# A change to a kernel

A Trainium2 kernel in raw Bass. Each change is traced through the code before it is run; then its result is given, and at the end why.

## The inputs

From the reference program:

~~~python
kernel_name = 'mk_seq_preln_d2_jaxref_r8_4d438c'
~~~

The reference program's inputs, by name, type and shape:

~~~text
L0_attn_query: float32 [8, 256, 256]
L0_attn_key: float32 [2, 256, 256]
L0_attn_value: float32 [2, 256, 256]
L0_attn_Wqkv: float32 [768, 256]
L0_attn_Wproj: float32 [256, 256]
L0_attn_bproj: float32 [256]
L0_ffn_select_weight: float32 [8, 256, 8]
L0_ffn_select_mean_diff: float32 [8, 256]
L0_ffn_imp_center: float32 [8]
L0_ffn_imp_slope: float32 [8]
L0_ffn_lora_update: float32 [8, 256, 8]
L0_ffn_lora_degen: float32 [8, 256, 8]
L0_ffn_bias_w: float32 [8, 256]
L0_ffn_debias_w: float32 [8, 256]
L1_attn_Wq: float32 [16, 256, 16]
L1_attn_bq: float32 [16, 16]
L1_attn_Wk: float32 [4, 256, 16]
L1_attn_bk: float32 [4, 16]
L1_attn_Wv: float32 [4, 256, 16]
L1_attn_bv: float32 [4, 16]
L1_ffn_router_w: float32 [32, 256]
L1_ffn_expert_bias: float32 [32]
L1_ffn_gate_w: float32 [32, 128, 256]
L1_ffn_up_w: float32 [32, 128, 256]
L1_ffn_down_w: float32 [32, 256, 128]
L1_ffn_shared_gate_w: float32 [128, 256]
L1_ffn_shared_up_w: float32 [128, 256]
L1_ffn_shared_down_w: float32 [256, 128]
~~~

## The kernel

This version passes the check below. Parts that the changes do not touch are left out, as marked.

~~~python
from contextlib import ExitStack
import numpy as np
import concourse.bass as bass
from concourse import mybir
ALU = mybir.AluOpType
ACT = mybir.ActivationFunctionType
AX = mybir.AxisListType
F32 = mybir.dt.float32
BF16 = mybir.dt.bfloat16
I32 = mybir.dt.int32
U32 = mybir.dt.uint32
P = 128
SEQS, SEQ, D = 8, 256, 256
TOKENS = SEQS * SEQ
# ... lines 15 to 21 left out
CS = SEQS // CHUNKS
# ... lines 23 to 34 left out
EXPERTS, INNER, TOPK = 32, 128, 4
# ... lines 36 to 41 left out
EW = 2 * KD * INNER + D
# ... lines 43 to 50 left out
    for c in range(CHUNKS):
        jobs += [(c, "Q0"), (c, "Q1"), (c, "K0"), (c, "K1")]
        if c + 1 < CHUNKS:
            jobs += [(c + 1, "T0"), (c + 1, "T1")]
        jobs += [(c, "V0"), (c, "V1")]
    return jobs
JOBS0 = front_jobs()
SPLIT0 = [j for j in JOBS0 if j[1][0] in "QK"]
WAVE = "ABCDEFGH"
TICKS = CHUNKS + len(WAVE) - 1
def wave(tick, order):
    return [(stage, tick - WAVE.index(stage)) for stage in order if 0 <= tick - WAVE.index(stage) < CHUNKS]
STAGE_JOBS = {"F": ("DN0", "DN1"), "B": ("OP0", "OP1"), "H": ("Q0", "Q1", "K0", "V0"), "D": ("SL0", "SL1"),
              "A": ("TA0", "TA1"), "E": ("TM0",), "G": ("TG0", "TG1"), "C": ("TC0", "TC1")}
JOBS1 = [(c, kind) for tick in range(TICKS) for stage, c in wave(tick, "FBHDAEGC") for kind in STAGE_JOBS[stage]]
JOBS1.insert(len(STAGE_JOBS["A"]), (0, "CN0"))
SPLIT1 = [j for j in JOBS1 if j[1][0] in "QK"]
NORM_STAGES = [at for tick in range(TICKS) for at in wave(tick, "FB")]
def turned_upto(job):
    return len([j for j in JOBS1[:job + 1] if j[1][0] == "T"])
def done_upto(job):
    return len([j for j in JOBS1[:job + 1] if j[1][0] != "T"])
PAIRS = (
    [[(qt, h, 2, SEQ) for qt in range(QT)] for h in range(0, HEADS, 2)],
    [[(0, h + 4 * i, 4, P) for i in range(2)] for h in range(0, HEADS, 8)]
    + [[(1, h + 2 * i, 2, SEQ) for i in range(2)] for h in range(0, HEADS, 4)],
)
LEAD = (5, 4)
TURN_MAX, COPY_MAX, TURN = 8, 9, 5
def pairs_at(layer, i):
    count = len(PAIRS[layer])
    first = count + LEAD[layer]
    steps = range(first + i * count // HEADS, first + (i + 1) * count // HEADS)
    return [divmod(k, count) for k in steps if k < SEQS * count]
def first_pairs(layer):
# ... lines 86 to 93 stand in the diff
def ring_uses(layer):
    uses = [("m", 0, 0)]
    for b in range(SEQS):
        for h in range(HEADS):
            uses.append(("s", b, h))
            if b and h == TURN:
                uses += [("t", b - 1, q) for q in range(QT)]
            if b + 1 < SEQS and h == TURN_MAX:
                uses.append(("m", b + 1, 0))
            if layer and h == RANKS_AT:
                uses += [("k", j, 0) for j in ended(b - 2)]
            if layer and b and h == ROWS_AT:
                uses.append(("x", b - 1, 0))
            if layer and h == LOGITS_AT:
# ... lines 108 to 115 stand in the diff
def before_job(job, kinds):
    return len([j for j in JOBS0[:job] if j[1][0] in kinds])
def heads_of_kv(layer, h):
    return h if layer == 0 else h // (HEADS // GROUPS)
def two_block_kernel(nc, x_in, wqkv0, wproj, bproj, wffn, debias, wdown, center, slope,
                     wqkv1, bq1, bk1, bv1, router, ebias, wexp_in, out):
    ctx = ExitStack()
    with ctx:
        def sb(name, shape, dt=F32):
            return ctx.enter_context(nc.sbuf_tensor(name, shape, dt))
        def sem(name):
            return ctx.enter_context(nc.semaphore(name))
        def cut(whole, start, size, shape=None, **axes):
            part = whole[:, start:start + size]
            return part.rearrange(shape, **axes) if shape else part
        STACK_C = HEADS * CHUNK
        X_AT, ONE_AT, LAND = 0, TILES * D, 3 * STACK_C
        NORMS_AT, SPLITS_AT = LAND, LAND + TILES * D
        RING_AT_F = CHUNKS * STACK_C
        CTX_AT = RING_AT_F + P_RING * 2 * SEQ
        V_AT = CTX_AT + TILES * D
        END_AT = V_AT + TILES * HEADS * VW
        V1_AT = CTX_AT + TILES * XW
        arena = sb("arena", [P, END_AT])
        x = cut(arena, X_AT, TILES * D, "p (t d) -> p t d", t=TILES)
        x_first = cut(arena, LAND, TILES * D, "p (t d) -> p t d", t=TILES)
        HALF_PARTS, RESTS_SIZE = SLOTS // 2 * PARTS * CHUNK // 2, RESTS * CHUNK
        def part_slots(ats):
            return [cut(arena, at + i * PARTS * CHUNK // 2, PARTS * CHUNK // 2).bitcast(BF16).rearrange(
                "p (a t) -> p a t", a=PARTS) for at in ats for i in range(SLOTS // 2)]
        parts0 = part_slots((RING_AT_F, LAND + TILES * D))
        rest0 = cut(arena, RING_AT_F + HALF_PARTS, RESTS_SIZE, "p (s t) -> p s t", s=RESTS)
        xn0 = cut(arena, RING_AT_F + HALF_PARTS + RESTS_SIZE, CT * D, "p (t d) -> p t d", t=CT)
        xnT0 = cut(arena, RING_AT_F + HALF_PARTS + RESTS_SIZE + CT * D, 2 * KD * CHUNK,
                   "p (b k t) -> p b k t", b=2, k=KD)
        xn1 = [cut(arena, NORMS_AT + i * CT * D, CT * D, "p (t d) -> p t d", t=CT) for i in range(3)]
        xn2 = [cut(arena, NORMS_AT + (3 + i) * CT * D, CT * D, "p (t d) -> p t d", t=CT) for i in range(2)]
        turned = [cut(arena, NORMS_AT + (5 + i) * CT * D, KD * CHUNK, "p (k t) -> p k t", k=KD) for i in range(3)]
        ctxT, x1T, x2T = turned
        xnT4 = cut(arena, SPLITS_AT, KD * TOKENS, "p (k t) -> p k t", k=KD)
# ... lines 156 to 175 left out
        slob = sb("slob", [P, NSEL])
        ident = sb("ident", [P, P])
        identb = sb("identb", [P, P], BF16)
        ones = sb("ones", [P, P])
        mask_s = sb("mask_s", [P, P], BF16)
        mask_t = sb("mask_t", [P, P], BF16)
        iota8 = sb("iota8", [P, NSEL])
        products = sb("products", [P, KD * FW])
        prod = cut(products, 0, KD * FW, "p (k f) -> p k f", k=KD)
        constb = sb("constb", [P, FW])
        stack = "p (h t) -> p h t"
        qs0 = [cut(arena, c * STACK_C, STACK_C // 2).bitcast(BF16).rearrange(stack, h=HEADS)[0:ROWS]
               for c in range(CHUNKS)]
        ks0 = [cut(arena, c * STACK_C + STACK_C // 2, STACK_C // 2).bitcast(BF16).rearrange(stack, h=HEADS)[0:ROWS]
               for c in range(CHUNKS)]
        qs1 = [cut(arena, ONE_AT + c * STACK_C // 2, STACK_C // 2).bitcast(BF16).rearrange(stack, h=HEADS)[0:ROWS]
               for c in range(CHUNKS)]
        KS1_AT, KS1_C = ONE_AT + CHUNKS * STACK_C // 2, GROUPS * CHUNK // 2
        ks1 = [cut(arena, KS1_AT + c * KS1_C, KS1_C).bitcast(BF16).rearrange(stack, h=GROUPS)[0:ROWS]
               for c in range(CHUNKS)]
        qs, ks = (qs0, qs1), (ks0, ks1)
        v = [cut(arena, V_AT, TILES * HEADS * VW, "p (t h w) -> p t h w", t=TILES, h=HEADS),
             cut(arena, V1_AT, TILES * GROUPS * VW, "p (t h w) -> p t h w", t=TILES, h=GROUPS)]
        PARTS_AT = NORMS_AT + 8 * CT * D
        parts = part_slots((PARTS_AT, PARTS_AT + HALF_PARTS + RESTS_SIZE))
        rest = cut(arena, PARTS_AT + HALF_PARTS, RESTS_SIZE, "p (s t) -> p s t", s=RESTS)
        junk = xn2[1]
        te = TILES * EXPERTS
        tile_expert = "p (t e) -> p t e"
        xn4 = cut(arena, CTX_AT, TILES * XW, "p (t d) -> p t d", t=TILES)
        exps = cut(arena, RING_AT_F, P_RING * 2 * SEQ)
        P_WIDTH = (2 * SEQ, SEQ + P)
        p_ring = [cut(exps, 0, P_RING * width, "p (r t) -> p r t", r=P_RING) for width in P_WIDTH]
        work = cut(exps, 0, TILES * TOPK * EXPERTS, "p (t k e) -> p t k e", t=TILES, k=TOPK)
        SMALL = ONE_AT + (EXPERTS - 2) * EW
        most = max(size for _, size in BATCHES) * QT * EXPERTS
        lg, soft, ex, ln = (cut(arena, SMALL + i * most, most, tile_expert, t=most // EXPERTS) for i in range(4))
        sbi = cut(arena, SMALL + 2 * most, most, tile_expert, t=most // EXPERTS)
        slots_e = cut(arena, SMALL + 3 * most, most, tile_expert, t=most // EXPERTS)
        grow = cut(arena, SMALL + 4 * most, most, tile_expert, t=most // EXPERTS)
        part = cut(arena, SMALL + 4 * most, most * TOPK, "p (t k e) -> p t k e", t=most // EXPERTS, k=TOPK)
        pvs_all = sb("pvs", [P, 4 * XW])
        mx = [sb(f"mx{i}", [P, QT, HEADS]) for i in range(2)]
        neg = sb("neg", [P, QT, 2, HEADS], BF16)
        negT = sb("negT", [2 * HEADS, SEQ], BF16)
        rec = sb("rec", [P, QT, HEADS])
        ROW_AT = V1_AT + TILES * GROUPS * VW
        GATE = CT * (FW + NSEL * SELW + MW)
        rowbuf = cut(arena, ROW_AT, QT * D + 2 * GATE)
        pvs = cut(pvs_all, 0, ROUNDS * SEQ, "p (g q) -> p g q", g=ROUNDS)
        att = cut(rowbuf, 0, QT * D, "p (q d) -> p q d", q=QT)
        ctx_rows = cut(arena, CTX_AT, TILES * D, "p (t d) -> p t d", t=TILES)
        ctx0 = cut(arena, CTX_AT, TILES * D, "p (j q h d) -> p j q h d", j=SEQS, q=QT, h=HEADS)
        st = sb("st", [P, TILES, 6])
        mv = sb("mv", [P, TILES, 2])
        var = sb("var", [P, TILES])
        sd = sb("sd", [P, TILES])
        rstd = sb("rstd", [P, TILES])
        nmean = sb("nmean", [P, TILES])
        shift = sb("shift", [P, TILES])
        mhalf = sb("mhalf", [P, CT])
        g, sq, mm = ([cut(rowbuf, QT * D + i * GATE + at, CT * size, "p (t f) -> p t f", t=CT) for i in range(2)]
                     for at, size in ((0, FW), (CT * FW, NSEL * SELW), (CT * (FW + NSEL * SELW), MW)))
        xx, top, least, keep = ([sb(f"{name}{i}", [P, CT]) for i in range(2)] for name in ("xx", "top", "least", "keep"))
        sc = [[sb(f"sc{n}_{i}", [P, CT, NSEL]) for i in range(4)] for n in range(2)]
        PICK_F = ROW_AT + QT * D
        pick = cut(arena, PICK_F, TILES * TOPK * EXPERTS, "p (t k e) -> p t k e", t=TILES, k=TOPK)
        sco = cut(arena, PICK_F + TOPK * te, te, tile_expert, t=TILES)
        trash = cut(arena, PICK_F + TOPK * te + te, BLOCKS)
        sg, su, se, sh = (cut(attn_w, i * CHUNK, CHUNK) for i in range(4))
        wsh = cut(exps, P_RING * P_WIDTH[1], EW)
        tagb, pad, valid = (cut(exps, 4 * CHUNK + i * BLOCKS, BLOCKS) for i in range(3))
        after = cut(arena, SMALL, EXPERTS * EXPERTS, "p (e f) -> p e f", e=EXPERTS)
        experts = cut(arena, ONE_AT, EXPERTS * EW)
        mT = [cut(pvs_all, i * CHUNK, CHUNK)[0:MW, :] for i in range(2)]
        xb = cut(pvs_all, 0, 4 * XW, "p (b d) -> p b d", b=4)
        wr = sb("wr", [P, KD, EXPERTS])
# ... lines 253 to 263 left out
        before = sb("before", [P, P], BF16)
# ... lines 265 to 269 left out
        chosen = cut(products, 0, te // 2).bitcast(BF16).rearrange(tile_expert, t=TILES)
# ... lines 271 to 276 left out
        yg = cut(arena, ONE_AT, TILES * TOPK * D, "p (t k d) -> p t k d", t=TILES, k=TOPK)
# ... lines 278 to 344 left out
        soft_exp = sem("soft_exp")
        soft_ready = sem("soft_ready")
        soft_added = sem("soft_added")
        root_ready = sem("root_ready")
        slots_read = sem("slots_read")
# ... lines 350 to 359 left out
        ranks_ready = sem("ranks_ready")
# ... lines 361 to 423 left out
        def wait_maxima(eng, n, b):
            if n == 0:
                eng.wait_ge(neg_by_pool, (b + 1) * 32)
            elif b < POOL_NEGS:
                eng.wait_ge(neg_by_pool, (SEQS + b + 1) * 32)
# ... lines 429 to 436 left out
        def root_of(eng, step, j):
            first, size = BATCHES[j]
# ... lines 439 to 451 left out
        def _(sp):
# ... lines 453 to 460 left out
            def place_ones(c):
                rows = cut(arena, c * STACK_C + STACK_C // 2, STACK_C // 2)
# ... lines 463 to 519 left out
            for b in range(SEQS):
# ... lines 521 to 533 left out
            sp.wait_ge(divided[1], SEQS * QT)
# ... lines 535 to 566 left out
        def _(pool):
# ... lines 568 to 602 left out
            for b in range(SEQS):
# ... lines 604 to 608 left out
            pool.wait_ge(divided[0], SEQS * QT)
# ... lines 610 to 629 left out
                for stage, c in wave(tick, "FBH"):
                    if stage == "H":
                        low(c)
                    else:
                        scale(stage, c)
            stack_maxima(1, 0)
            pool.iota(iota_p[:, :], [[0, 1]], base=0, channel_multiplier=1,
                      allow_small_or_imprecise_dtypes=True).then_inc(tables_made, 1)
            pool.iota(tok4[:, :, :].rearrange("p t k -> p (t k)"), [[P * TOPK, TILES], [1, TOPK]], base=0,
                      channel_multiplier=TOPK, allow_small_or_imprecise_dtypes=True).then_inc(tables_made, 1)
            pool.iota(trash, [[P, BLOCKS]], base=TOKENS * TOPK, channel_multiplier=1,
                      allow_small_or_imprecise_dtypes=True).then_inc(tables_made, 1)
            def scale_rows(b):
                at = slice(b * QT, (b + 1) * QT)
                pool.wait_ge(rows_var, b + 1)
                pool.tensor_tensor(rstd[:, at], var[:, at], mhalf[:, 0:QT], ALU.pow).then_inc(rows_root, 1)
                pool.wait_ge(rows_root, b + 1)
                pool.tensor_tensor(shift[:, at], nmean[:, at], rstd[:, at], ALU.mult).then_inc(rows_scaled, 1)
            def scatter(j, start, end):
                pool.wait_ge(slots_ready, j + 1)
                for n in range(start, end):
                    t, k = divmod(BATCHES[j][0] * QT * TOPK + n, TOPK)
                    pool.indirect_dma_start(xs, bass.IndirectOffsetOnAxis(ap=slot[:, t, k:k + 1], axis=0),
                                            xn4[:, t, :], None).then_inc(scattered, 16)
            for b in range(POOL_MASKS):
                for h in range(HEADS):
                    i = b * HEADS + h
                    diagonal = p_ring[1][:, i % P_RING, :].rearrange("p (a q) -> p a q", a=3)[:, 0:3:2, :]
                    pool.wait_ge(exp_ready[1], i + 1)
                    pool.affine_select(out=diagonal, in_=diagonal, compare_op=ALU.is_ge, fill=0.0, base=0,
                                       pattern=[[0, 2], [1, P]], channel_multiplier=-1).then_inc(exp_masked, 1)
                    if b and h == NORMS[0] - 1:
                        scale_rows(b - 1)
                    if h == COPY_MAX and b + 1 < POOL_NEGS:
                        stack_maxima(1, b + 1)
# ... lines 665 to 683 stand in the diff
                    pool.wait_ge(dest_ready, 4 * i + j + 1)
                    pool.wait_ge(yb_copied, 4 * i + j + 1)
                    pool.wait_ge(block_passed, 4 * i + j + 1)
                    pool.tensor_tensor(spare[:, :], mhalf[:, 0:1], mhalf[:, 0:1], ALU.mult).then_inc(block_passed, 1)
                    pool.indirect_dma_start(ys, bass.IndirectOffsetOnAxis(ap=goes[:, j:j + 1], axis=0),
                                            yb[j], None).then_inc(y_stored[j], 16)
        @block.scalar
        def _(act):
            def front():
                def middle(j):
                    i = j % SLOTS
                    job = JOBS0.index(SPLIT0[j])
                    act.wait_ge(front_done, before_job(job + 1, "QKV"))
                    act.activation(parts0[i][:, 1, :], rest0[:, j % RESTS, :], ACT.Copy).then_inc(mid_ready[0], 1)
                def deviation(c):
                    at = slice(c * CT, (c + 1) * CT)
                    act.wait_ge(var_ready[0], c + 1)
                    act.activation(sd[:, at], var[:, at], ACT.Sqrt).then_inc(sd_ready, 1)
                deviation(0)
                deviation(1)
                for job, (c, kind) in enumerate(JOBS0):
                    src = bank[job % JOB_BANKS]
                    if kind == "V1" and c + 2 < CHUNKS:
                        deviation(c + 2)
                    if kind[0] == "T":
                        act.wait_ge(job_ready[0], job + 1)
                        act.activation(xnT0[:, c % 2, int(kind[1]), :], src, ACT.Copy).then_inc(front_turned, 1)
                    elif kind[0] in "QK":
                        j = SPLIT0.index((c, kind))
                        i = j % SLOTS
                        if j >= SLOTS:
                            wait_saved(act, 0, [j - SLOTS])
                        act.wait_ge(job_ready[0], job + 1)
                        act.activation(parts0[i][:, 0, :], src, ACT.Copy).then_inc(hi_ready[0], 1)
                        if j % 4:
# ... lines 719 to 792 left out
            def shared_tanh(c):
                act.wait_ge(sgu_clipped, c + 1)
                act.activation(se, sg, ACT.Tanh, scale=0.5).then_inc(stanh_ready, 1)
            def soften(j):
                n = BATCHES[j][1] * QT
# ... lines 798 to 801 left out
            def attention(n):
                copy_maxima(n, 0)
                for b in range(SEQS):
                    for s in range(HEADS):
# ... lines 806 to 811 left out
                        if s == COPY_MAX and b + 1 < SEQS:
                            copy_maxima(n, b + 1)
                        if s % ROUND == 3 and i >= ROUND:
                            copy_sums(n, i // ROUND - 1)
                        if n and b and s in NORMS:
                            normalize_row(b - 1, NORMS.index(s))
                        if n and b and s == ROWS_AT:
                            copy_rows(b - 1)
                        if n and s == SOFT_AT:
                            for j in ended(b - 1):
                                soften(j)
                        if n and b == SEQS - 1 and s == CLIP_AT + 1:
                            shared_tanh(0)
                copy_sums(n, SEQS * ROUNDS - 1)
            front()
            wait_saved(act, 0, range(len(SPLIT0)))
            attention(0)
            act.wait_ge(weights_loaded, 16 * len(WEIGHTS))
            for tick in range(TICKS):
                for stage, c in wave(tick, "HAEGC"):
                    if stage == "H":
                        high(c)
                    elif stage == "E":
                        turn_copy(c, "TM0", mT[c % 2])
                    else:
                        for k in range(KD):
                            turn_copy(c, f"T{stage}{k}", turned["ACG".index(stage)][:, k, :])
                for stage, c in wave(tick, "FBHDC"):
                    if stage == "F":
                        normalize("F", c, xn2[c % 2], xn2_ready)
                    elif stage == "B":
                        normalize("B", c, xn1[c % 3], xn1_ready)
                    elif stage == "H":
                        middle(c)
                    elif stage == "D":
                        gate_exp(c)
                    else:
# ... lines 849 to 859 stand in the diff
                act.wait_ge(xb_turned, b + 1)
                act.activation(xbT[:, p, :, :].rearrange("p k t -> p (k t)"), bank[p][:, 0:D], ACT.Copy
                               ).then_inc(xbT_copied, 1)
            def gate_tanh(b, p):
                act.wait_ge(gu_clipped, b + 1)
                act.activation(ge[:, p, :], gu[:, p, 0, :], ACT.Tanh, scale=0.5).then_inc(ge_ready, 1)
            def store_y(b, p, q, stored):
                act.wait_ge(y_ready, b + 1)
                if stored is not None:
                    act.wait_ge(y_stored[q], stored)
                act.activation(yb[q], bank[6 + p][:, 0:D], ACT.Copy).then_inc(yb_copied, 1)
            def copy_hidT(b, p, again):
                act.wait_ge(hid_turned, b + 1)
                if again:
                    act.wait_ge(y_ready, b - 1)
                act.activation(hidT[:, p, :], bank[4 + p][:, 0:P], ACT.Copy).then_inc(hidT_copied, 1)
            def act_step(s, p, q, first=8, stored=None):
                if first >= 3:
                    copy_hidT(s - 3, 1 - p, first >= 5)
                copy_xbT(s, p)
                if first >= 4:
                    store_y(s - 4, p, q, stored)
                if first >= 1:
                    gate_tanh(s - 1, 1 - p)
            for s in range(8):
                act_step(s, s % 2, s % 4, s)
            trips = block_trips(act)
            with act.Fori(2, trips) as i:
                for j in range(4):
                    act_step(4 * i + j, j % 2, j, stored=(i - 1) * 16)
            end = trips * 4
            copy_hidT(end - 3, 1, True)
            store_y(end - 4, 0, 0, (trips - 1) * 16)
            gate_tanh(end - 1, 1)
            copy_hidT(end - 2, 0, True)
# ... lines 895 to 903 left out
        def _(pe):
# ... lines 905 to 1119 left out
            def logits(j):
                first, size = BATCHES[j]
# ... lines 1122 to 1130 left out
            def ranks(j):
                first, size = BATCHES[j]
                t0, n = first * QT, size * QT
                wait_ring(1, ("k", j, 0))
                pe.wait_ge(chosen_ready, j + 1)
                dst = st_bank[RING_AT[1]["k", j, 0] % 3]
                pe.matmul(dst[:, 0:n * EXPERTS], before[:, :], chosen[:, t0:t0 + n, :].rearrange("p t e -> p (t e)"),
                          start=True, stop=False, skip_group_check=True)
                for t in range(t0):
                    pe.matmul(dst[:, 0:n * EXPERTS], onesb[:, :],
                              chosen[:, t, :].unsqueeze(1).broadcast_to([P, n, EXPERTS]),
                              start=False, stop=False, skip_group_check=True)
                for t in range(1, n):
                    ins = pe.matmul(dst[:, t * EXPERTS:n * EXPERTS], onesb[:, :],
                                    chosen[:, t0:t0 + n - t, :].rearrange("p t e -> p (t e)"),
                                    start=False, stop=(t == n - 1), skip_group_check=True)
                ins.then_inc(ranks_ready, 1)
# ... lines 1148 to 1152 left out
            def spread():
                pe.wait_ge(values_made, 1)
                for i in range(4):
                    ins = pe.matmul(bank[6][:, i * P:i * P + BLOCKS], vec[:, i:i + 1].broadcast_to([P, P]),
                                    ident[:, 0:BLOCKS], start=True, stop=True)
                ins.then_inc(spread_ready, 1)
            def shared_up(c):
                if c >= 2:
                    pe.wait_ge(sdown_added, 2 * (c - 1))
                else:
                    pe.wait_ge(unit_done[1], SEQS * len(PAIRS[1]))
                for j in range(2):
                    for k in range(KD):
                        at0 = k * 2 * INNER + j * INNER
                        ins = pe.matmul(bank[2 * (c % 2) + j][:, :], wsh[:, at0:at0 + INNER],
                                        xnT4[:, k, c * CHUNK:(c + 1) * CHUNK], start=(k == 0), stop=(k == KD - 1))
                ins.then_inc(sgu_ready, 1)
            def shared_down(c):
                pe.wait_ge(shid_ready, c + 1)
                for j in range(2):
                    for t in range(2):
                        at0 = (2 * j + t) * P
                        ins = pe.matmul(bank[2 * (c % 2) + j][:, t * D:(t + 1) * D], sh[:, at0:at0 + P],
                                        wsh[:, 2 * KD * INNER:EW], start=True, stop=True)
                    ins.then_inc(sdown_ready, 1)
            def attention(n):
# ... lines 1179 to 1184 left out
                            pe.wait_ge(mid_done, done_upto(len(JOBS1)))
                            pe.wait_ge(ones1_made, 1)
                        turn_maxima(n, 0)
                for b in range(SEQS):
                    wait_maxima(pe, n, b)
                    if n == 0:
                        if b // CS + 1 < CHUNKS:
                            pe.wait_ge(ones_placed, (CHUNKS - 1) * 16)
                        else:
                            pe.wait_ge(last_ones, 16)
                    for s in range(HEADS):
                        i = b * HEADS + s
                        scores(n, b, s)
                        if s % ROUND == 2 and i >= ROUND:
                            values(n, i // ROUND - 1)
                        for at in pairs_at(n, i):
                            pair(n, *at)
                        if b > 0 and s == TURN:
                            turn_back(n, b - 1)
                        if s == TURN_MAX and b + 1 < SEQS:
                            turn_maxima(n, b + 1)
                        if n and s == RANKS_AT:
                            for j in ended(b - 2):
                                ranks(j)
                        if n and b and s == ROWS_AT:
                            turn_rows(b - 1)
                        if n and s == LOGITS_AT:
                            for j in ended(b - 1):
                                logits(j)
                        if n and b == SEQS - 1 and s == UP_AT:
                            pe.wait_ge(shared_loaded, 16)
                            shared_up(0)
                        if n and b == SEQS - 1 and s == DOWN_AT:
                            shared_down(0)
                values(n, SEQS * ROUNDS - 1)
# ... lines 1220 to 1235 stand in the diff
            pe.wait_ge(front_done, before_job(len(JOBS0) - JOB_BANKS + 4, "QKV"))
            attention(0)
            pe.wait_ge(divided[0], SEQS * QT)
            for tick in range(TICKS):
                middle(tick)
            pe.wait_ge(mid_turned, turned_upto(len(JOBS1)))
            pe.wait_ge(mid_done, done_upto(len(JOBS1) - 5))
            attention(1)
            pe.wait_ge(experts_loaded, 16 * 9)
            pe.wait_ge(blocks_ready, 1)
            pe.wait_ge(sdown_added, TOKENS // CHUNK * 2)
            def turn_block(i, q):
                p = q % 2
                pe.wait_ge(xb_loaded[q], (i + 1) * 16)
                for k in range(KD):
                    ins = pe.transpose(bank[p][:, k * P:(k + 1) * P], xb[:, q, k * P:(k + 1) * P], ident[:, :])
                ins.then_inc(xb_turned, 1)
            def experts_of(first):
                return nc.values_load_multi_w_load_instructions(
                    eb_i[0:1, bass.ds(first, 8)], engines=[mybir.EngineType.PE], min_val=0, max_val=EXPERTS - 1,
                    skip_runtime_bounds_check_because="the vector engine clamps every entry to the last expert")[1]
            def gate_up(b, e, p):
                pe.wait_ge(xbT_copied, b + 1)
                for k in range(KD):
                    ins = pe.matmul(bank[2 + p][:, 0:2 * INNER], xbT[:, p, k, :],
                                    experts[:, bass.ds(e * EW + k * 2 * INNER, 2 * INNER)],
                                    start=(k == 0), stop=(k == KD - 1))
                ins.then_inc(gu_ready, 1)
            def turn_hidden(b, p):
                pe.wait_ge(hid_ready, b + 1)
                pe.transpose(bank[4 + p][:, 0:P], hid[:, p, :], ident[:, :]).then_inc(hid_turned, 1)
            def down(b, e, p):
                pe.wait_ge(hidT_copied, b + 1)
                pe.matmul(bank[6 + p][:, 0:D], hidT[:, p, :], experts[:, bass.ds(e * EW + 2 * KD * INNER, D)],
                          start=True, stop=True).then_inc(y_ready, 1)
# ... lines 1271 to 1304 left out
        def _(dve):
# ... lines 1306 to 1441 left out
            def shared_clip(c):
                dve.wait_ge(sgu_ready, c + 1)
                if c:
                    dve.wait_ge(stanh_ready, c)
                    dve.wait_ge(shid_ready, c)
                up = 2 * (c % 2)
                dve.tensor_scalar(sg, bank[up][:, :], CLAMP, -CLAMP, ALU.min, ALU.max)
                dve.tensor_scalar(su, bank[up + 1][:, :], CLAMP, -CLAMP, ALU.min, ALU.max).then_inc(sgu_clipped, 1)
            def shared_hidden(c):
                dve.wait_ge(sgu_clipped, c + 1)
                then(dve.scalar_tensor_tensor(out=su, in0=sg, scalar=0.5, in1=su, op0=ALU.mult, op1=ALU.mult))
                dve.wait_ge(stanh_ready, c + 1)
                if c:
                    dve.wait_ge(sdown_ready, 2 * c)
                dve.scalar_tensor_tensor(out=sh, in0=se, scalar=1.0, in1=su, op0=ALU.add, op1=ALU.mult
                                         ).then_inc(shid_ready, 1)
            def shared_add(c):
                for j in range(2):
                    dve.wait_ge(sdown_ready, 2 * c + j + 1)
                    xt = x[:, c * CT + 2 * j:c * CT + 2 * j + 2, :]
                    dve.tensor_tensor(xt, xt, bank[2 * (c % 2) + j][:, :].rearrange("p (t d) -> p t d", t=2), ALU.add
                                      ).then_inc(sdown_added, 1)
# ... lines 1464 to 1494 left out
            def place_blocks():
                dve.wait_ge(spread_ready, 1)
                starts, owners, froms, ends = (bank[6][:, i * P:i * P + BLOCKS] for i in range(4))
                dve.tensor_copy(start_i[:, :], starts[0:1, :])
                dve.tensor_copy(eb_i[:, :], owners[0:1, :])
                dve.tensor_scalar(tagb, owners, TAG, None, ALU.mult)
                then(dve.tensor_scalar(valid, froms, iota_p[:, 0:1], None, ALU.is_le))
                then(dve.scalar_tensor_tensor(out=valid, in0=ends, scalar=iota_p[:, 0:1], in1=valid,
                                              op0=ALU.is_gt, op1=ALU.mult))
                then(dve.scalar_tensor_tensor(out=pad, in0=valid, scalar=0.0, in1=trash, op0=ALU.is_equal, op1=ALU.mult))
                then(dve.tensor_scalar(trips_i[:, 0:1], upto[0:1, EXPERTS - 1:EXPERTS], float(3 - 4 * FEWEST), None, ALU.add))
                dve.tensor_scalar(trips_i[:, 1:2], trips_i[:, 0:1], 2, None, ALU.logical_shift_right).then_inc(blocks_ready, 1)
# ... lines 1507 to 1535 left out
            def read_logits(j):
                n = BATCHES[j][1] * QT
                dve.wait_ge(logits_ready, j + 1)
                src = st_bank[RING_AT[1]["l", j, 0] % 3][:, 0:n * EXPERTS].rearrange("p (t e) -> p t e", t=n)
                step(1, dve.tensor_copy(lg[:, 0:n, :], src))
                dve.scalar_tensor_tensor(out=soft[:, 0:n, :], in0=lg[:, 0:n, :], scalar=-1.0, in1=lg[:, 0:n, :],
                                         op0=ALU.mult, op1=ALU.min).then_inc(logits_read, 1)
            def add_soft(j):
                n = BATCHES[j][1] * QT
# ... lines 1545 to 1549 left out
            def top_four(j):
                first, size = BATCHES[j]
# ... lines 1552 to 1562 left out
            def pick_four(j):
                first, size = BATCHES[j]
# ... lines 1565 to 1576 left out
            def find_slots(j):
                first, size = BATCHES[j]
# ... lines 1579 to 1583 left out
                ins = dve.scalar_tensor_tensor(out=slots_e[:, 0:n, :],
# ... lines 1585 to 1588 left out
                step(1, dve.tensor_tensor(part[:, 0:n, :, :], pick[:, at, :, :],
                                          slots_e[:, 0:n, :].unsqueeze(2).broadcast_to(by_pick), ALU.mult))
                step(1, dve.tensor_reduce(pk[1][:, at, :], part[:, 0:n, :, :], AX.X, ALU.add))
                dve.tensor_copy(slot[:, at, :], pk[1][:, at, :]).then_inc(slots_ready, 1)
            def divide(n, b):
                for qt in range(QT):
                    dve.wait_ge(turned_back[n], b * QT + qt + 1)
                    pv = st_bank[RING_AT[n]["t", b, qt] % 3].rearrange("p (h d) -> p h d", d=32)
                    step(n, dve.reciprocal(rec[:, qt, :], pv[:, :, HD]))
                    if n == 0:
                        for e in range(2):
                            heads = slice(e * SEQS, (e + 1) * SEQS)
                            ins = dve.tensor_tensor(ctx0[:, :, qt, 2 * b + e, :],
                                                    pv[:, heads, 0:HD],
                                                    rec[:, qt, heads].unsqueeze(2).broadcast_to([P, SEQS, HD]),
                                                    ALU.mult)
                    else:
                        ins = dve.tensor_tensor(att[:, qt, :].rearrange("p (h d) -> p h d", d=HD), pv[:, :, 0:HD],
                                                rec[:, qt, :].unsqueeze(2).broadcast_to([P, HEADS, HD]), ALU.mult)
                    ins.then_inc(divided[n], 1)
                if n == 1:
                    dve.wait_ge(divided[1], (b + 1) * QT)
                    xb_ = x[:, b * QT:(b + 1) * QT, :]
                    step(n, dve.tensor_tensor(xb_, xb_, att[:, :, :], ALU.add))
                    row_statistics(b)
            def attention(n):
                for b, k in first_pairs(n):
                    pair(n, b, k)
                for b in range(SEQS):
                    for s in range(HEADS):
                        for at in pairs_at(n, b * HEADS + s):
                            pair(n, *at)
                        if b > 0 and s == TURN:
                            divide(n, b - 1)
                        if n and s == LOGITS_AT:
                            for j in ended(b - 1):
                                read_logits(j)
                        if n and s == SCORES_AT:
                            for j in ended(b - 2):
                                add_soft(j)
                        if n and s == TOP_AT:
                            for j in ended(b - 2):
                                top_four(j)
                        if n and s == PICK_AT:
                            for j in ended(b - 2):
                                pick_four(j)
                        if n and s == SLOTS_AT:
                            for j in ended(b - 2):
                                find_slots(j)
                        if n and b == SEQS - 1 and s == CLIP_AT:
                            shared_clip(0)
                        if n and b == SEQS - 1 and s == HIDDEN_AT:
# ... lines 1641 to 1662 stand in the diff
            dve.wait_ge(weights_loaded, 16 * len(WEIGHTS))
            sel_w = wf[:, :, 0:NSEL * SELW].rearrange("p k (n s) -> p k n s", s=SELW)
            dif_w = wf[:, :, NSEL * SELW:NSEL * SELW + NSEL]
            upd_w = wf[:, :, NSEL * SELW + NSEL:FW].rearrange("p k (n s) -> p k n s", s=LORA)
            for k in range(KD):
                dve.tensor_tensor(prod[:, k, 0:NSEL * SELW].rearrange("p (n s) -> p n s", s=SELW), sel_w[:, k],
                                  dif_w[:, k].unsqueeze(2).broadcast_to([P, NSEL, SELW]), ALU.mult)
                dve.scalar_tensor_tensor(out=prod[:, k, NSEL * SELW:NSEL * SELW + NSEL], in0=dif_w[:, k],
                                         scalar=0.5, in1=dif_w[:, k], op0=ALU.mult, op1=ALU.mult)
                ins = dve.tensor_tensor(prod[:, k, NSEL * SELW + NSEL:FW].rearrange("p (n s) -> p n s", s=LORA),
                                        upd_w[:, k], wdb[:, k].unsqueeze(2).broadcast_to([P, NSEL, LORA]), ALU.mult)
            ins.then_inc(products_made, 1)
            dve.wait_ge(job_ready[1], JOBS1.index((0, "CN0")) + 1)
            dve.tensor_copy(constb[:, :], mid_bank(JOBS1.index((0, "CN0")))[:, 0:FW]).then_inc(mid_done, 1)
            dve.wait_ge(bias_added, 1)
            for tick in range(TICKS):
                for stage, c in wave(tick, "FBHD"):
                    if stage == "F":
                        dve.wait_ge(kept, c + 1)
                        add_pairs(c, ("DN0", "DN1"))
                        statistics(c, "DN1")
                    elif stage == "B":
                        add_pairs(c, ("OP0", "OP1"))
                        statistics(c, "OP1")
                    elif stage == "H":
                        project(c)
                    else:
                        gate_inputs(c)
# ... lines 1691 to 1699 stand in the diff
                dve.wait_ge(gu_ready, b + 1)
                dve.tensor_scalar(gu[:, p, :, :].rearrange("p g i -> p (g i)"), bank[2 + p][:, 0:2 * INNER],
                                  CLAMP, -CLAMP, ALU.min, ALU.max).then_inc(gu_clipped, 1)
            def product(b, p):
                dve.wait_ge(gu_clipped, b + 1)
                dve.scalar_tensor_tensor(out=gu[:, p, 1, :], in0=gu[:, p, 0, :], scalar=0.5, in1=gu[:, p, 1, :],
                                         op0=ALU.mult, op1=ALU.mult).then_inc(hid_step, 1)
            def hidden(b, p, again):
                dve.wait_ge(hid_step, b + 1)
                dve.wait_ge(ge_ready, b + 1)
                if again:
                    dve.wait_ge(hid_turned, b - 1)
                dve.scalar_tensor_tensor(out=hid[:, p, :], in0=ge[:, p, :], scalar=1.0, in1=gu[:, p, 1, :],
                                         op0=ALU.add, op1=ALU.mult).then_inc(hid_ready, 1)
            def read_tags(b, q):
                dve.wait_ge(xb_turned, b + 1)
                dve.tensor_tensor(tag4[:, q, :], xb[:, q, D:XW], tagb[:, bass.ds(b, 1)].broadcast_to([P, TOPK]),
                                  ALU.subtract).then_inc(dest_read, 1)
            def find_nearest(b, q):
                dve.wait_ge(dest_read, b + 1)
                dve.tensor_reduce(near[:, q:q + 1], tag4[:, q, :], AX.X, ALU.min, apply_absolute_value=True
                                  ).then_inc(dest_near, 1)
            def find_rows(b, q, stored):
                dve.wait_ge(dest_near, b + 1)
                if stored is not None:
                    dve.wait_ge(y_stored[q], stored)
                dve.scalar_tensor_tensor(out=goes[:, q:q + 1], in0=near[:, q:q + 1], scalar=float(TOKENS * TOPK - 1),
                                         in1=pad[:, bass.ds(b, 1)], op0=ALU.min, op1=ALU.max).then_inc(dest_ready, 1)
            def dve_step_moe(s, p, q, first=8, stored=None):
                clip(s - 1, 1 - p)
                product(s - 1, 1 - p)
                read_tags(s - 1, (q - 1) % 4)
                if first >= 4:
                    find_nearest(s - 4, q)
                hidden(s - 1, 1 - p, first >= 3)
# ... lines 1735 to 1790 left out
def kernel(**inputs):
# ... lines 1792 to 1803 left out
    return r.results[0]["out"].reshape(SEQS, SEQ, D)
~~~

## The check

Each version is built for the chip and then run in the instruction-level simulator with its race detector on. The run must end, and the outputs must be finite and agree with the reference within bounds. A version can fail by a data race, a semaphore race, a deadlock, NaN or inf, wrong values, a read of memory that it has not written, or a refusal by the build. The simulator fills memory that was never written with NaN and refuses most reads of bytes that still belong to an earlier tile.

## Change 1, to the kernel above

~~~diff
--- before.py
+++ after.py
@@ -86,8 +86,8 @@
     count = len(PAIRS[layer])
     return [divmod(k, count) for k in range(count + LEAD[layer])]
 POOL_NEGS, POOL_MASKS = 4, 4
-UP_AT, CLIP_AT, HIDDEN_AT, DOWN_AT, ADD_AT = 1, 2, 6, 8, 12
-BATCHES = ((0, 2), (2, 2), (4, 2), (6, 1), (7, 1))
+UP_AT, CLIP_AT, HIDDEN_AT, DOWN_AT, ADD_AT = 1, 2, 6, 11, 14
+BATCHES = ((0, 2), (2, 2), (4, 1), (5, 1), (6, 1), (7, 1))
 NORMS, ROWS_AT, LOGITS_AT, SOFT_AT, SCORES_AT, TOP_AT, PICK_AT, RANKS_AT, SLOTS_AT = (8, 10), 12, 14, 15, 1, 3, 8, 10, 11
 def ended(b):
     return [j for j, (first, size) in enumerate(BATCHES) if first + size - 1 == b]
@@ -108,8 +108,8 @@
                 uses += [("l", j, 0) for j in ended(b - 1)]
     uses += [("t", SEQS - 1, q) for q in range(QT)]
     if layer:
-        uses += [("k", j, 0) for j in ended(SEQS - 2)] + [("x", SEQS - 1, 0)]
-        uses += [(kind, j, 0) for kind in "lk" for j in ended(SEQS - 1)]
+        uses += [("x", SEQS - 1, 0)] + [("l", j, 0) for j in ended(SEQS - 1)]
+        uses += [("k", j, 0) for b in (SEQS - 2, SEQS - 1) for j in ended(b)]
     return uses
 RING_USES = [ring_uses(layer) for layer in range(2)]
 RING_AT = [{use: n for n, use in enumerate(uses)} for uses in RING_USES]
@@ -665,19 +665,19 @@
             pool.wait_ge(xs_cleared, 16)
             scatter(0, 0, 5)
             scale_rows(3)
-            scatter(0, 5, 13)
+            scatter(0, 5, 16)
             scale_rows(4)
-            scatter(0, 13, 16)
-            scatter(1, 0, 5)
+            scatter(1, 0, 8)
             scale_rows(5)
-            scatter(1, 5, 13)
+            scatter(1, 8, 16)
+            scatter(2, 0, 4)
             scale_rows(6)
-            scatter(1, 13, 16)
-            scatter(2, 0, 5)
+            scatter(2, 4, 8)
+            scatter(3, 0, 4)
             scale_rows(7)
-            scatter(2, 5, 16)
-            scatter(3, 0, 8)
+            scatter(3, 4, 8)
             scatter(4, 0, 8)
+            scatter(5, 0, 8)
             pool.tensor_tensor(spare[:, :], mhalf[:, 0:1], mhalf[:, 0:1], ALU.mult).then_inc(block_passed, 1)
             with pool.Fori(0, block_trips(pool)) as i:
                 for j in range(4):
@@ -849,11 +849,11 @@
                         squares(c)
             wait_saved(act, 1, range(len(SPLIT1)))
             attention(1)
-            shared_tanh(1)
             for q in range(QT):
                 normalize_row(SEQS - 1, q)
             copy_rows(SEQS - 1)
             soften(len(BATCHES) - 1)
+            shared_tanh(1)
             shared_tanh(2)
             shared_tanh(3)
             def copy_xbT(b, p):
@@ -1220,16 +1220,16 @@
                 turn_back(n, SEQS - 1)
                 if n:
                     shared_up(1)
-                    ranks(len(BATCHES) - 2)
                     turn_rows(SEQS - 1)
                     logits(len(BATCHES) - 1)
-                    shared_down(1)
+                    ranks(len(BATCHES) - 2)
                     shared_up(2)
                     ranks(len(BATCHES) - 1)
                     count()
+                    spread()
+                    shared_down(1)
+                    shared_up(3)
                     shared_down(2)
-                    shared_up(3)
-                    spread()
                     shared_down(3)
             front()
             pe.wait_ge(front_turned, CHUNKS * KD)
@@ -1641,22 +1641,17 @@
                             shared_hidden(0)
                         if n and b == SEQS - 1 and s == ADD_AT:
                             shared_add(0)
+                divide(n, SEQS - 1)
                 if n:
                     add_soft(len(BATCHES) - 2)
-                divide(n, SEQS - 1)
-                if n:
                     top_four(len(BATCHES) - 2)
                     pick_four(len(BATCHES) - 2)
-                    shared_clip(1)
+                    read_logits(len(BATCHES) - 1)
                     find_slots(len(BATCHES) - 2)
-                    shared_hidden(1)
-                    read_logits(len(BATCHES) - 1)
-                    shared_add(1)
-                    shared_clip(2)
                     add_soft(len(BATCHES) - 1)
                     top_four(len(BATCHES) - 1)
                     pick_four(len(BATCHES) - 1)
-                    shared_hidden(2)
+                    shared_clip(1)
                     find_slots(len(BATCHES) - 1)
             front()
             attention(0)
@@ -1691,9 +1686,13 @@
                         gate(c)
             attention(1)
             count_blocks()
+            shared_hidden(1)
+            place_blocks()
+            shared_add(1)
+            shared_clip(2)
+            shared_hidden(2)
+            shared_clip(3)
             shared_add(2)
-            shared_clip(3)
-            place_blocks()
             shared_hidden(3)
             shared_add(3)
             def clip(b, p):
~~~

### Trace

1. The diff, in order.
 - Constants: DOWN_AT 8 to 11, ADD_AT 12 to 14. BATCHES goes from five entries to six: sizes 2, 2, 1, 1, 1, 1.
 - ring_uses tail: now x(7), l(5), k(4), k(5) over the three st_bank slots.
 - Pool: the scatter split, and where scale_rows sits between its parts.
 - ACT: shared_tanh(1) moves behind soften(last).
 - PE: ranks(4) goes behind logits(5). spread goes ahead of shared_down(1), and shared_up(3) ahead of shared_down(2).
 - DVE tail: divide comes first, read_logits(5) goes ahead of find_slots(4), and shared_clip(1) goes late. After count_blocks the shared steps are reordered around place_blocks.

2. Do the scatters cover every row? Sizes times QT*TOPK are 16, 16, 8, 8, 8, 8. The calls are scatter(0) 0-5, 5-16; (1) 0-8, 8-16; (2) 0-4, 4-8; (3) 0-4, 4-8; (4) 0-8; (5) 0-8. The total is 64, equal to TILES*TOPK = 16*4. Tile starts are BATCHES[j][0]*QT = 0, 4, 8, 10, 12, 14, with no gap.

3. Can Pool starve the row pipeline? `scatter` waits `slots_ready >= j + 1`.
 - scale_rows(4) follows batch 0, whose slots come at b=3, s=11.
 - scale_rows(5) follows scatter(1), with slots at b=5, s=11. Rows 5 are divided at b=6, s=5.
 - scale_rows(6) follows scatter(2,0,4). Batch 2 ends at sequence 4, so its slots come at b=6, s=11, before rows 6 are divided at b=7, s=5.
 - scale_rows(7) follows scatter(3,0,4), with slots at b=7, s=11, before divide(1, 7).
 Each wait points backwards, so no cycle starts here.

4. Ring order. The uses are t(7,0), t(7,1), x(7), l(5), k(4), k(5). PE issues turn_back(7), turn_rows(7), logits(5), ranks(4), ranks(5), the same order. l(5) takes the slot of t(7,0), k(4) that of t(7,1), k(5) that of x(7). DVE divides both t uses first and ACT copies x without needing k. The body of wait_ring is left out; the printed order contains no cycle.

5. Shared banks in the PE tail. shared_up(1) fills banks 2 and 3. shared_up(2) waits `sdown_added >= 2`, met by shared_add(0) inside attention, then fills banks 0 and 1. spread waits values_made from count_blocks, which DVE runs before it touches shared_hidden(1). shared_down(1) waits shid_ready 2. shared_up(3) waits sdown_added 4, met by shared_add(1), which DVE issues after place_blocks, and place_blocks needs only spread. shared_down(2) waits shid_ready 3, and shared_clip(2) and shared_hidden(2) precede shared_clip(3) on DVE. shared_hidden(3) waits sdown_ready 6, from shared_down(2). The chain runs to its end.

6. sg, su, se, sh. shared_clip(2) waits stanh_ready 2 and shid_ready 2, so tanh(1) and hidden(1) are done with sg and su. ACT reaches shared_tanh(1) after soften(5). soften(5) rests on read_logits(5), which DVE issues before shared_clip(1). add_soft(5) needs soften(5), which ACT issues before the tanh that waits for the clip. No circular wait. In attention, shared_down(0) at 11 precedes shared_add(0) at 14, and clip and hidden come at 2 and 6.

7. The scratch buffers shared by batches. `most` is 2*QT*EXPERTS = 128 columns both before and after. The declarations give:
 - lg, soft, ex, ln at SMALL + 0, 128, 256, 384.
 - sbi at SMALL + 2*most, which is ex.
 - `slots_e = cut(arena, SMALL + 3 * most, ...)`, which is ln, byte for byte.
 Inside attention, batch 2 has read_logits at b=5, s=14, soften at s=15, add_soft at b=6, s=1, and find_slots at b=6, s=11. Batch 3's read_logits comes at b=6, s=14, after find_slots(2). For b=7 batch 3's slots at s=11 precede read_logits(4) at s=14. The one-step spacing holds there.

8. The tail is different. Before the change DVE ran find_slots(3), then read_logits(4). Now it runs pick_four(4), read_logits(5), find_slots(4), add_soft(5). read_logits(5) ends with `.then_inc(logits_read, 1)`, raising logits_read to 6. ACT's soften(5) turns soft into ex and then ln for 64 columns. Its output ln for batch 5 occupies SMALL+384 to SMALL+447. find_slots(4) has n = 2, so `slots_e[:, 0:n, :]` is the same 64 columns. It writes them and then reads them in the multiply with pick.

9. Is something ordering the two? find_slots(4) is gated on ranks(4), which PE issues after logits(5). Nothing printed ties it to soften(5). In the other direction, soften(5) would need to wait for find_slots(4). One candidate is the semaphore slots_read, whose waiters are not printed. Lines 798-801 of soften are left out: four lines, the size of a wait on logits_read, an Exp, a wait on soft_exp and the Ln. With the old program order the logits_read wait alone covered slots_e, since find_slots was earlier on DVE, so no further wait was needed. slots_read would naturally release the rank bank of the ring.

10. What would an unordered pair do? If Ln lands first, find_slots(4) overwrites ln and add_soft(5) reads slot numbers. If it lands between the write and the read of slots_e, the scatter offsets are softplus values. The Trainium skill's overview says the engines run in parallel and meet only through semaphores, so neither order is assured. DVE queue order says nothing about ACT.

11. Remaining places. sbi over ex: top_four(4) and pick_four(4) both precede read_logits(5), so soften(5) writing ex is behind them. lg and soft of batch 4 are likewise finished. `part` and `grow` start at +512, past ln, and are DVE scratch here. place_blocks writes tagb, pad and valid within exps; wsh lies past P_RING * P_WIDTH[1], so shared_up(3) is not disturbed.

12. Weighing. Counts, ring and waits hold. The riskiest new overlap is ln of batch 5 against slots_e of batch 4, the same bytes on two engines, with no printed line ordering them. Only an unseen wait inside soften could close it. The forecast is that the race detector reports ACT's write of ln against DVE's accesses of slots_e in the layer-1 tail, ahead of any value comparison.

Verdict before the run: it fails with a data race (chance of passing: 27 in 100).

### Result

The version failed with a data race.

~~~text
RaceCondition: Single-core race (core 0)
WRITE(arena) without proper synchronization with prior op WRITE(arena) which is DVE instruction #730, but this WRITE is only synchronized with DVE instructions through #729.
Prior Instruction I-8336 : DVE TensorScalarPtr wait:S[ranks_ready]>=5 out=[dt.float32@arena_set+27520:[[45312, 128], [1, 64]]] in=[dt.float32@iota32_set:[[32, 128], [0, 2], [1, 32]], 2048, dt.float32@banks_set+3072:[[4096, 128], [1, 64]]] op0=AluOpType.mult reverse0=False op1=AluOpType.add reverse1=False apply_transpose=False is_tensor_scalar_addr=False is_scalar_tensor_tensor=True is_tensor_tensor_scan=False negate_second_output=False  update:S[slots_read]++1
Current Instruction I-2477 : ACT Activation wait:S[soft_exp]>=6 out=[dt.float32@arena_set+27520:[[45312, 128], [1, 64]]] in=[dt.float32@arena_set+27392:[[45312, 128], [1, 64]], 1, 1, 0] func=ActivationFunctionType.Ln  update:S[soft_ready]++1
~~~

## Trying a fix

Steps 8 to 10 found this fault. ACT's Ln in soften(5) waits soft_exp >= 6 and is ordered through DVE #729 only; its 64 columns at arena+27520 are slots_e, written by find_slots(4), DVE #730, under ranks_ready >= 5. slots_ready >= 5 covers that write and the later read.

~~~diff
--- before.py
+++ after.py
@@ -853,4 +853,5 @@
                 normalize_row(SEQS - 1, q)
             copy_rows(SEQS - 1)
+            act.wait_ge(slots_ready, len(BATCHES) - 1)
             soften(len(BATCHES) - 1)
             shared_tanh(1)
~~~

The fifth slots_ready increment comes from the last instruction of find_slots(4), after the multiply that reads slots_e, so Ln follows both accesses. The new wait could only deadlock if find_slots(4), or work in front of it, needed soften(5) or another ACT instruction behind the wait. It needs ranks(4), which PE issues after logits(5), and the ACT copies in front of those precede the wait. The sixth increment follows soften(5) through add_soft(5). The remaining risk is a second fault in the reordered shared steps, hidden until now. Chance of passing: 84 in 100.

The patched version passed the check.

The run confirms that the fifth `slots_ready` increment orders the Ln behind `find_slots(4)`, and shows no second fault; the patched version was not run on a chip. The patch cures the fault and keeps the reordering of change 1. It orders more than the fault needs: the wait stands before all of `soften(5)`, so the Exp also waits for `find_slots(4)`, though only the Ln writes the shared bytes. The early `read_logits(5)` therefore no longer lets any of `soften(5)` run beside `find_slots(4)`. That the sixth increment follows `soften(5)` rests on left-out lines of `add_soft`.

## Why change 1 failed

The deciding rule is in the code and the message: one address, two engines, no wait between them. Before the change, `find_slots` of the second-last batch stood ahead of the last `read_logits` on DVE, so the wait behind `logits_read` also covered `slots_e`. The Trainium skill's architecture page says engines run in parallel and meet only through semaphores. A chip could therefore scatter rows by softplus values or feed slot numbers into `add_soft`.

The trace in hindsight. The forecast was right. Steps 7 to 9 decided it and hold: the shared offset, the moved `read_logits`, and the old order that had made one wait enough. Step 9 rested on left-out lines of `soften` and on a guess about who waits on `slots_read`. The message settles that doubt, since nothing orders the Ln behind the write of `slots_e`. The pass of the patched version agrees with steps 2 to 6, which found no cycle or miscount.

To carry over. When a change reorders one engine's steps so that the next batch is released earlier, list every scratch cut that shares bytes with a buffer another engine reads or writes for that batch, and check whether the old program order was what kept the two apart.
